# A change to a kernel

A Trainium2 kernel in raw Bass. Each change is traced through the code before it is run; then its result is given, and at the end why.

## The inputs

From the reference program:

~~~python
kernel_name = 'mk_recurrent_d1_jaxref_r8_1aa4d4'
_drawn_inputs = setup_inputs
def setup_inputs(seed: int=0):
    np.random.seed(seed)
    _w = jnp.asarray
    def _L0_attn_setup():
        import jax, jax.numpy as jnp
        import numpy as np
        DIM = 128
        DIM_HEADS = 128
        HEADS = 8
        DHEAD = DIM_HEADS // HEADS
        EPS = 1e-06
        def _l2norm(t, axis=-1):
            n = jnp.sqrt(jnp.sum(t * t, axis=axis, keepdims=True))
            return t / jnp.maximum(n, 1e-12)
        key = jax.random.key(seed)
        k1, k2, k3 = jax.random.split(key, 3)
        x = jax.random.normal(k1, (8, 512, DIM), dtype=jnp.float32)
        norm_weight = jnp.ones((DIM,), dtype=jnp.float32)
        w_qkv = jax.random.normal(k2, (3 * DIM_HEADS, DIM), dtype=jnp.float32) * (1.0 / np.sqrt(DIM))
        temperature = jnp.zeros((HEADS, 1, 1), dtype=jnp.float32)
        w_out = jax.random.normal(k3, (DIM, DIM_HEADS), dtype=jnp.float32) * (1.0 / np.sqrt(DIM_HEADS))
        return {'x': x, 'norm_weight': norm_weight, 'w_qkv': w_qkv, 'temperature': temperature, 'w_out': w_out}
    _L0_attn_in = _L0_attn_setup()
    def _L0_ffn_setup():
        import jax, jax.numpy as jnp
        import numpy as np
        B, S, D, E, F = (2, 256, 128, 8, 512)
        key = jax.random.key(seed)
        ks = jax.random.split(key, 4)
        return {'hidden_states': jax.random.normal(ks[0], (B, S, D), dtype=jnp.float32), 'Wr': jax.random.normal(ks[1], (D, E), dtype=jnp.float32) * (1.0 / np.sqrt(D)), 'W1': jax.random.normal(ks[2], (E, D, F), dtype=jnp.float32) * (1.0 / np.sqrt(D)), 'b1': jnp.zeros((E, F), dtype=jnp.float32), 'W2': jax.random.normal(ks[3], (E, F, D), dtype=jnp.float32) * (1.0 / np.sqrt(F)), 'b2': jnp.zeros((E, D), dtype=jnp.float32)}
    _L0_ffn_in = _L0_ffn_setup()
    _d = {'L0_attn_x': _L0_attn_in['x'], 'L0_attn_norm_weight': _L0_attn_in['norm_weight'], 'L0_attn_w_qkv': _L0_attn_in['w_qkv'], 'L0_attn_temperature': _L0_attn_in['temperature'], 'L0_attn_w_out': _L0_attn_in['w_out'], 'L0_ffn_Wr': _L0_ffn_in['Wr'], 'L0_ffn_W1': _L0_ffn_in['W1'], 'L0_ffn_b1': _L0_ffn_in['b1'], 'L0_ffn_W2': _L0_ffn_in['W2'], 'L0_ffn_b2': _L0_ffn_in['b2']}
    _x0 = _d['L0_attn_x']
    _d['L0_attn_x'] = jax.random.normal(jax.random.fold_in(jax.random.key(seed), 1), (2, 1024, 128), dtype=_x0.dtype)
    del _x0
    return _d
def setup_inputs(seed=0):
    import zlib
    import numpy as np
    out = dict(_drawn_inputs(seed))
    spreads = {'L0_attn_norm_weight': (1.0, 0.6),
     'L0_attn_temperature': (0.0, 2.0),
     'L0_ffn_b1': (0.0, 0.8),
     'L0_ffn_b2': (0.0, 0.8)}
    factors = {}
    for name, (base, spread) in spreads.items():
        noise = np.random.default_rng([zlib.crc32(name.encode()), seed]).standard_normal(out[name].shape)
        drawn = base * np.exp(spread * noise) if base else spread * noise
        out[name] = jnp.asarray(drawn.astype(out[name].dtype))
    for name, factor in factors.items():
        out[name] = (out[name] * factor).astype(out[name].dtype)
    return out
~~~

## The kernel

This version passes the check below. Parts that the changes do not touch are left out, as marked.

~~~python
from contextlib import ExitStack
import concourse.bass as bass
from concourse import mybir
F32 = mybir.dt.float32
F32R = mybir.dt.float32r
BF16 = mybir.dt.bfloat16
I32 = mybir.dt.int32
ALU = mybir.AluOpType
ACT = mybir.ActivationFunctionType
AX_X = mybir.AxisListType.X
At = bass.IndirectOffsetOnAxis
P = 128
NB = 2
NJ = 16
JB = NJ // NB
T = P * NJ
E = 8
F = 512
FC = F // P
NT = T // P + E - 1
DH = 16
SHIFT = 7
WARM_UP = 5
RING = 4
NORM_DVE = (2, 3, 4)
FLIGHT = 4
XT_RING = 6
EARLY = 2
MAT_TURN = 3
SHIFTED, RSTD, RA, RB, HALF_P = P, P + 1, P + 2, P + 3, P + 4
ROW = P + 8
LN_EPS = 1e-5
RMS_EPS = 1e-6
NORM_FLOOR = 1e-12
OUTSIDE = 1e30
SLOT_CUTS = (0, 5)
SLOTS_POOL = 14
BEFORE_RANK = 4
NOWHERE = 4 * T
def attention_of(turn):
    return [k for k in range(NT) if max(k + 1, MAT_TURN + k // 2) == turn]
def build(nc, x, norm_w, w_qkv, temperature, w_out, w_r, w1, b1, w2, b2, out):
    x_v = x.rearrange("b (p j) d -> b p j d", p=P)
    out_v = out.rearrange("b n d -> (b n) d")
    rows = nc.dram_tensor("token_rows", (T, ROW), F32).ap()
    rows_v = rows.rearrange("(b p j) r -> b p j r", b=NB, p=P)
    with ExitStack() as ctx:
        def sb(name, shape, dt=F32):
            return ctx.enter_context(nc.sbuf_tensor(name, shape, dt))
        def bank(name):
            return ctx.enter_context(nc.psum_tensor(name, [P, 512], F32))
        def sem(name):
            return ctx.enter_context(nc.semaphore(name))
# ... lines 54 to 56 left out
        before = sb("before", [P, P], BF16)
# ... lines 58 to 68 left out
        xe = sb("xe", [P, NJ, ROW])
# ... lines 70 to 81 left out
        shift = sb("shift", [P, 2, NJ])
        rs = sb("rs", [P, 2, NJ])
        rt = sb("rt", [P, 2, NJ])
        xr = sb("xr", [P, NJ, P])
# ... lines 86 to 91 left out
        below = sb("below", [P, NJ, E])
        expo = sb("expo", [P, NJ, E])
# ... lines 94 to 96 left out
        tiles_i = sb("tiles_i", [P, 2, E], I32)
# ... lines 98 to 107 left out
        token1 = sb("token1", [P, NT])
        from_row = sb("from_row", [P, NT], I32)
        to_row = sb("to_row", [P, NT], I32)
        et = sb("et", [P, NT, E - 1])
        ef = sb("ef", [P, NT])
        of_e = sb("of_e", [E, NT])
        e128_at = sb("e128_at", [1, NT], I32)
        e512_at = sb("e512_at", [1, NT], I32)
        b1t = sb("b1t", [P, FC, NT])
        wqkT = sb("wqkT", [P, 2 * P])
        woutT = sb("woutT", [P, P])
        gram = sb("gram", [P, NB, P])
        gw = sb("gw", [P, NB, 2 * P])
        prod = sb("prod", [P, NB, 2 * P])
# ... lines 122 to 136 left out
        xg = sb("xg", [P, NT, ROW])
# ... lines 138 to 142 left out
        w1r = [sb(f"w1r{i}", [P, F]) for i in range(RING)]
# ... lines 144 to 148 left out
        banks = [bank(f"bank{i}") for i in range(8)]
        hT_ps, xT_ps, y_ps, s_ps = banks[4:6], banks[6:8], (banks[0], banks[3]), banks[1:3]
        logits_ps = banks[4][:, 0:NJ * E].rearrange("p (j e) -> p j e", e=E)
        rank_ps = banks[5][:, 0:(NJ + 1) * E].rearrange("p (j e) -> p j e", e=E)
        wmean_ps, temp_ps = banks[6][:, 0:E], banks[6][:, E:E + 1]
        slots_ps = banks[6][:, 0:2 * NT].rearrange("p (g t) -> p g t", g=2)
        wT_ps = banks[7]
        gram_ps = banks[7][:, 0:NB * P].rearrange("p (b c) -> p b c", b=NB)
        gw_ps = banks[0][:, :].rearrange("p (b c) -> p b c", b=NB)
        sim_ps = banks[1][:, 0:NB * P].rearrange("p (b c) -> p b c", b=NB)
        norm_ps = banks[2][:, 0:NB * P + NB]
        b1_ps = banks[3][:, 0:FC * NT].rearrange("p (c t) -> p c t", c=FC)
        mid_ps = banks[3][:, 0:NB * P].rearrange("p (b c) -> p b c", b=NB)
        mat_ps = banks[2][:, 0:NB * P].rearrange("p (b c) -> p b c", b=NB)
        x_in = [sem(f"x_in{i}") for i in range(NJ // 4)]
        att_w_in = sem("att_w_in")
        wr_in = sem("wr_in")
        w1_in = [sem(f"w1_in{i}") for i in range(RING)]
        w2_in, b1_in, b2_in = sem("w2_in"), sem("b1_in"), sem("b2_in")
        rows_out = sem("rows_out")
        row_in = [sem(f"row_in{i}") for i in range(FLIGHT)]
        result_out = sem("result_out")
        pool_step, dve_step = sem("pool_step"), sem("dve_step")
        warm_ready, ident_ready, const_ready = sem("warm_ready"), sem("ident_ready"), sem("const_ready")
        var_ready, root_ready, rs_ready = sem("var_ready"), sem("root_ready"), sem("rs_ready")
        shift_ready = sem("shift_ready")
        wmean_done, wrc_ready, ln_ready = sem("wmean_done"), sem("wrc_ready"), sem("ln_ready")
        xT_tok_done, xT_tok_ready = sem("xT_tok_done"), sem("xT_tok_ready")
        xr_pool, xr_act = sem("xr_pool"), sem("xr_act")
        logits_done, below_ready, expo_ready = sem("logits_done"), sem("below_ready"), sem("expo_ready")
        chosen_ready, rank_done, tags_ready = sem("chosen_ready"), sem("rank_done"), sem("tags_ready")
        in_slot_ready, in_slot_pool, slots_done = sem("in_slot_ready"), sem("in_slot_pool"), sem("slots_done")
        ab_ready, in_tile_ready, id_tags_ready = sem("ab_ready"), sem("in_tile_ready"), sem("id_tags_ready")
        scalars_ready, from_ready, to_ready, tables_ready = (
            sem("scalars_ready"), sem("from_ready"), sem("to_ready"), sem("tables_ready"))
        b1t_done, b1t_ready = sem("b1t_done"), sem("b1t_ready")
        wT_done, wT_ready, temp_done = sem("wT_done"), sem("wT_ready"), sem("temp_done")
        gram_done, gram_ready, gw_done, gw_ready = sem("gram_done"), sem("gram_ready"), sem("gw_done"), sem("gw_ready")
        prod_ready, norm_done, n2_ready = sem("prod_ready"), sem("norm_done"), sem("n2_ready")
        nln_ready, nroot_ready, etemp_ready = sem("nln_ready"), sem("nroot_ready"), sem("etemp_ready")
        sim_ready, prob_ready, att_ready = sem("sim_ready"), sem("prob_ready"), sem("att_ready")
        mid_done, mid_ready, mat_done, mat_ready = sem("mid_done"), sem("mid_ready"), sem("mat_done"), sem("mat_ready")
        xn_ready, xT_done, xT_ready = sem("xn_ready"), sem("xT_done"), sem("xT_ready")
        xT_split, mat_split = sem("xT_split"), sem("mat_split")
        xT_early = sem("xT_early")
        xn_dve = sem("xn_dve")
        hT_done, gelu_ready = sem("hT_done"), sem("gelu_ready")
        s_done, s0_ready, s_ready = sem("s_done"), sem("s0_ready"), sem("s_ready")
        y_done, z_ready, tanh_ready = sem("y_done"), sem("z_ready"), sem("tanh_ready")
        q_done, u_done, o_ready = sem("q_done"), sem("u_done"), sem("o_ready")
        def need(eng, semaphore, value):
            if not isinstance(value, int) or value > 0:
                eng.wait_ge(semaphore, value)
        biases = b2s[:].rearrange("p e d -> p (e d)")
        w1_v = w1.rearrange("e d f -> (e d) f")
        def offsets(engine, table, most):
            return nc.values_load_multi_w_load_instructions(
                table[0:1, :], engines=[engine], min_val=0, max_val=most,
                skip_runtime_bounds_check_because="an expert is 0 to 7 by its construction")[1]
        block = ctx.enter_context(nc.Block())
        @block.sync
        def _(sp):
            for i in range(NJ // 4):
                j = i * 4 % JB
                sp.dma_start(xe[:, i * 4:(i + 1) * 4, 0:P], x_v[i * 4 // JB, :, j:j + 4, :]).then_inc(x_in[i], 16)
            sp.dma_start(wqkv[:], w_qkv.rearrange("(s o) c -> o s c", s=3)).then_inc(att_w_in, 16)
            sp.dma_start(wout[:], w_out).then_inc(att_w_in, 16)
            sp.dma_start(w2s[:].rearrange("f (e c d) -> f e c d", e=E, c=FC),
                         w2.rearrange("e (c f) d -> f e c d", c=FC)).then_inc(w2_in, 16)
            sp.dma_start(b1s[:], b1).then_inc(b1_in, 16)
            sp.dma_start(b2s[:], b2.partition_broadcast(P)).then_inc(b2_in, 16)
            sp.wait_ge(scalars_ready, 1)
            for b in range(NB):
                sp.dma_start(rows_v[b], xe[:, b * JB:(b + 1) * JB, :]).then_inc(rows_out, 16)
            sp.wait_ge(tables_ready, 1)
            row_off = offsets(mybir.EngineType.SP, e128_at, (E - 1) * P)
            for k in range(NT):
                need(sp, hT_done, k - RING + 1)
                sp.dma_start(w1r[k % RING][:], w1_v[bass.ds(row_off[k], P), :]).then_inc(w1_in[k % RING], 16)
        @block.gpsimd
        def _(pool):
            steps = [0]
            def link(ins):
                steps[0] += 1
                ins.then_inc(pool_step, 1)
                pool.wait_ge(pool_step, steps[0])
            g = nc.gpsimd
            g.memset(ones_bf[:], 1.0)
# ... lines 237 to 261 left out
            g.affine_select(out=hr, in_=ones[0:E, :].rearrange("p (h i) -> p h i", i=DH), compare_op=ALU.is_equal,
                            fill=0.0, base=0, pattern=[[-1, E], [0, DH]], channel_multiplier=1
                            ).then_inc(const_ready, 1)
            pool.wait_ge(rs_ready, 1)
            pool.wait_ge(shift_ready, 1)
            for j in range(0, NJ, 2):
                g.tensor_scalar(xr[:, j, :], xe[:, j, 0:P], rs[:, 1, j:j + 1], shift[:, 1, j:j + 1],
                                ALU.mult, ALU.add).then_inc(xr_pool, 1)
            pool.wait_ge(ab_ready, 1)
            for j in range(SLOTS_POOL, NJ):
                g.tensor_scalar(in_slot[:, j, :], slot_iota[:], ab_i[:, 1, j:j + 1], None, ALU.is_equal
                                ).then_inc(in_slot_pool, 1)
            pool.wait_ge(gw_ready, 1)
            for b in range(NB):
                g.tensor_tensor(prod[:, b, :], gw[:, b, :], wqkT[:], ALU.mult).then_inc(prod_ready, 1)
            pool.wait_ge(rows_out, 16 * NB)
            pool.wait_ge(from_ready, 1)
            for k in range(NT):
                if k >= FLIGHT:
                    pool.wait_ge(row_in[k % FLIGHT], 16 * (k // FLIGHT))
                g.indirect_dma_start(xg[:, k, :], None, rows, At(ap=from_row[:, k:k + 1], axis=0)
                                     ).then_inc(row_in[k % FLIGHT], 16)
            pool.wait_ge(to_ready, 1)
            for k in range(NT):
                pool.wait_ge(o_ready, k + 1)
                g.indirect_dma_start(out_v, At(ap=to_row[:, k:k + 1], axis=0), xg[:, k, 0:P], None,
                                     bounds_check=T - 1, oob_is_err=False).then_inc(result_out, 16)
            pool.wait_ge(result_out, 16 * NT)
        @block.vector
        def _(dve):
            v = nc.vector
            steps = [0]
            def link(ins):
                steps[0] += 1
                ins.then_inc(dve_step, 1)
                dve.wait_ge(dve_step, steps[0])
            def mark(ins):
                steps[0] += 1
                ins.then_inc(dve_step, 1)
                return steps[0]
            def after(count):
                dve.wait_ge(dve_step, count)
            for j in range(NJ):
                if j % 4 == 0:
                    dve.wait_ge(x_in[j // 4], 16)
                if j == 2:
                    dve.wait_ge(wmean_done, 1)
                    v.scalar_tensor_tensor(out=wrc[:], in0=wmean_ps, scalar=-1.0 / P, in1=wr[:],
                                           op0=ALU.mult, op1=ALU.add).then_inc(wrc_ready, 1)
                last = v.bn_stats(stats[:, j, :], xe[:, j, 0:P])
            link(last)
# ... lines 313 to 373 left out
            place_at = mark(v.tensor_tensor(place[:], rank_ps[:, 0:NJ, :], base[:].unsqueeze(1).to_broadcast([P, NJ, E]), ALU.add))
            after(et_at)
            et_at = mark(v.tensor_reduce(ef[:], et[:], AX_X, ALU.add))
            after(place_at)
            place_at = mark(v.tensor_tensor(place[:], place[:], chosen[:, 0:NJ, :], ALU.mult))
            after(et_at)
            v.tensor_scalar(e128_at[:], ef[0:1, :], float(P), None, ALU.mult)
            after(place_at)
            with nc.allow_low_precision(reason="sums of whole numbers below 2**24, and int32 holds them"):
                place_at = mark(v.tensor_reduce(pos_i[:], place[:], AX_X, ALU.add))
            v.tensor_scalar(e512_at[:], ef[0:1, :], float(F), None, ALU.mult)
            v.tensor_scalar(of_e[:], ef[0:E, :], own_e[:, 0:1], None, ALU.is_equal).then_inc(tables_ready, 1)
            after(place_at)
            v.tensor_scalar(ab_i[:, 0, :], pos_i[:], SHIFT, None, ALU.arith_shift_right)
            link(v.tensor_scalar(ab_i[:, 1, :], pos_i[:], P - 1, None, ALU.bitwise_and))
            v.tensor_copy(ab[:], ab_i[:]).then_inc(ab_ready, 1)
            dve.wait_ge(ab_ready, 1)
            v.tensor_tensor(in_tile[:], ab[:, 0, :].unsqueeze(2).to_broadcast([P, NJ, NT]),
                            tile_iota[:].unsqueeze(1).to_broadcast([P, NJ, NT]), ALU.is_equal).then_inc(in_tile_ready, 1)
            for lo, hi in zip(SLOT_CUTS, SLOT_CUTS[1:] + (SLOTS_POOL,)):
                v.tensor_tensor(in_slot[:, lo:hi, :], ab[:, 1, lo:hi].unsqueeze(2).to_broadcast([P, hi - lo, P]),
                                slot_iota[:].unsqueeze(1).to_broadcast([P, hi - lo, P]), ALU.is_equal
                                ).then_inc(in_slot_ready, 1)
                if lo == 0:
                    dve.wait_ge(in_tile_ready, 1)
                    v.tensor_tensor(tagged[:, :, 1, :], in_tile[:], id_j[:].unsqueeze(2).to_broadcast([P, NJ, NT]),
                                    ALU.mult).then_inc(tags_ready, 1)
            dve.wait_ge(slots_done, 1)
            link(v.tensor_copy(late[:], slots_ps[:, 1, :]))
            link(v.tensor_tensor(token1[:], late[:], slots_ps[:, 0, :], ALU.add))
            v.tensor_scalar(from_row[:], token1[:], -1.0, 0.0, ALU.add, ALU.max).then_inc(from_ready, 1)
            dve.wait_ge(norm_done, 1)
            v.tensor_scalar(n2[:], norm_ps, NORM_FLOOR * NORM_FLOOR, None, ALU.max).then_inc(n2_ready, 1)
            link(v.tensor_scalar(late[:], token1[:], 0.0, float(NOWHERE), ALU.is_equal, ALU.mult))
            link(v.tensor_tensor(token1[:], late[:], token1[:], ALU.add))
            v.tensor_scalar(to_row[:], token1[:], -1.0, None, ALU.add).then_inc(to_ready, 1)
            dve.wait_ge(n2_ready, 1)
            dve.wait_ge(nroot_ready, 1)
            link(v.scalar_tensor_tensor(out=nt_[:], in0=ni[:], scalar=-0.5, in1=ni[:], op0=ALU.mult, op1=ALU.mult))
# ... lines 413 to 420 left out
            link(v.tensor_tensor(sim[:], sim[:], head_gap[:].unsqueeze(1).to_broadcast([P, NB, P]), ALU.add))
            v.tensor_reduce(smin[:], sim[:], AX_X, ALU.min).then_inc(sim_ready, 1)
            dve.wait_ge(prob_ready, 1)
            link(v.reciprocal(pinv[:], psumA[:]))
# ... lines 425 to 427 left out
            def keep_xT(k):
                dve.wait_ge(xT_done, k + 1)
                need(dve, hT_done, k - XT_RING + 1)
                v.tensor_copy(xTs[k % XT_RING][:], xT_ps[k % 2][:, 0:P]).then_inc(xT_ready, 1)
            def normalise(k):
                dve.wait_ge(row_in[k % FLIGHT], 16 * (k // FLIGHT + 1))
                dve.wait_ge(xT_done, k - 1)
                v.tensor_scalar(xns[k % 2][:], xg[:, k, 0:P], xg[:, k, RSTD:RSTD + 1], xg[:, k, SHIFTED:SHIFTED + 1],
                                ALU.mult, ALU.add).then_inc(xn_dve, 1)
            def split_xT(k):
                if k < EARLY:
                    dve.wait_ge(xT_early, k + 1)
                else:
                    dve.wait_ge(xT_ready, k + 1 - EARLY)
                need(dve, s_done, k - RING + 1)
                kept, hi, lo = xTs[k % XT_RING], xT_hi[k % RING], xT_lo[k % RING]
                link(v.tensor_copy(hi[:], kept[:]))
                v.tensor_tensor(lo[:], kept[:], hi[:], ALU.subtract).then_inc(xT_split, 1)
            def attention(k):
                dve.wait_ge(s0_ready, k + 1)
                row = xg[:, bass.ds(k, 1), :].rearrange("p a r -> p (a r)")
                acc = sg[:, bass.ds(k, 1), :].rearrange("p a r -> p (a r)")
                v.scalar_tensor_tensor(out=acc, in0=s_ps[k % 2][:, P:2 * P], scalar=row[:, RB:RB + 1], in1=acc,
                                       op0=ALU.mult, op1=ALU.add).then_inc(s_ready, 1)
            def ffn_out(k, odd):
                dve.wait_ge(y_done, k + 1)
                v.tensor_tensor(zs[odd][:], y_ps[odd][:, 0:P], biases[:, bass.ds(b_off[k], P)], ALU.add).then_inc(z_ready, 1)
            def gate(k, odd):
                dve.wait_ge(tanh_ready, k + 1)
                need(dve, u_done, k - RING + 1)
                v.scalar_tensor_tensor(out=qs[k % RING][:], in0=th[odd][:], scalar=1.0, in1=zs[odd][:],
                                       op0=ALU.add, op1=ALU.mult).then_inc(q_done, 1)
            def times_attention(k):
                acc = sg[:, bass.ds(k, 1), :].rearrange("p a r -> p (a r)")
                dve.wait_ge(q_done, k + 1)
                dve.wait_ge(s_ready, k + 1)
                need(dve, o_ready, k)
                v.tensor_tensor(us[:], qs[k % RING][:], acc, ALU.mult).then_inc(u_done, 1)
            def add_x(k):
                row = xg[:, bass.ds(k, 1), :].rearrange("p a r -> p (a r)")
                dve.wait_ge(u_done, k + 1)
                v.tensor_tensor(row[:, 0:P], us[:], row[:, 0:P], ALU.add).then_inc(o_ready, 1)
            def turn(i, odd):
                def on(k):
                    return 0 <= k < NT
                if i + 3 in NORM_DVE:
                    normalise(i + 3)
                if EARLY <= i + 2 < NT:
                    keep_xT(i + 2)
                for k in attention_of(i - 1):
                    attention(k)
                if on(i - 2):
                    gate(i - 2, odd)
                for k in attention_of(i - 1):
                    times_attention(k)
                    add_x(k)
                for k in attention_of(i + 1):
                    split_xT(k)
                if on(i - 1):
                    ffn_out(i - 1, 1 - odd)
            dve.wait_ge(b2_in, 16)
            dve.wait_ge(tables_ready, 1)
            b_off = offsets(mybir.EngineType.DVE, e128_at, (E - 1) * P)
            normalise(2)
            turn(0, 0)
            turn(1, 1)
            dve.wait_ge(mat_ready, 1)
            link(v.tensor_copy(mat_hi[:], mat[:]))
            v.tensor_tensor(mat_lo[:], mat[:], mat_hi[:], ALU.subtract).then_inc(mat_split, 1)
            for i in range(2, NT + 2):
                turn(i, i % 2)
        @block.scalar
        def _(act):
# ... lines 501 to 505 left out
            for g4 in range(4):
                act.wait_ge(xT_tok_done, g4 + 1)
                a.activation(xT[:, g4 * F:(g4 + 1) * F], banks[g4][:], ACT.Copy).then_inc(xT_tok_ready, 1)
            act.wait_ge(var_ready, 1)
            a.activation(root[:], v12[:], ACT.Ln).then_inc(ln_ready, 1)
            act.wait_ge(ln_ready, 1)
            a.activation(root[:], root[:], ACT.Exp, scale=-0.5).then_inc(root_ready, 1)
            act.wait_ge(wT_done, 1)
            act.wait_ge(att_w_in, 64)
            a.activation(wqkT[:], wT_ps[:, 0:2 * P], ACT.Copy, scale=nw[:, 0:1])
            a.activation(woutT[:], wT_ps[:, 2 * P:3 * P], ACT.Copy).then_inc(wT_ready, 1)
            act.wait_ge(temp_done, 1)
            a.activation(etemp[:], temp_ps, ACT.Exp).then_inc(etemp_ready, 1)
            act.wait_ge(rs_ready, 1)
            act.wait_ge(shift_ready, 1)
            for j in range(1, NJ, 2):
                a.activation(xr[:, j, :], xe[:, j, 0:P], ACT.Identity, bias=shift[:, 1, j:j + 1],
                             scale=rs[:, 1, j:j + 1]).then_inc(xr_act, 1)
                if j == 3:
                    act.wait_ge(below_ready, 1)
                    a.activation(expo[:], below[:], ACT.Exp).then_inc(expo_ready, 1)
            act.wait_ge(gram_done, 1)
            a.activation(gram[:], gram_ps, ACT.Copy).then_inc(gram_ready, 1)
            act.wait_ge(gw_done, 1)
            a.activation(gw[:], gw_ps, ACT.Copy).then_inc(gw_ready, 1)
            act.wait_ge(in_tile_ready, 1)
            for b in range(NB):
                half = slice(b * JB, (b + 1) * JB)
                last = a.activation(tagged[:, half, 0, :], in_tile[:, half, :], ACT.Copy, scale=id_p[:, b:b + 1])
            last.then_inc(id_tags_ready, 1)
            act.wait_ge(n2_ready, 1)
            a.activation(ni[:], n2[:], ACT.Ln).then_inc(nln_ready, 1)
            act.wait_ge(nln_ready, 1)
            a.activation(ni[:], ni[:], ACT.Exp, scale=-0.5).then_inc(nroot_ready, 1)
            act.wait_ge(b1t_done, 1)
            a.activation(b1t[:], b1_ps, ACT.Copy).then_inc(b1t_ready, 1)
            def normalise(k, odd):
                act.wait_ge(row_in[k % FLIGHT], 16 * (k // FLIGHT + 1))
                need(act, xT_done, k - 1)
                a.activation(xns[odd][:], xg[:, k, 0:P], ACT.Identity, bias=xg[:, k, SHIFTED:SHIFTED + 1],
                             scale=xg[:, k, RSTD:RSTD + 1]).then_inc(xn_ready, 1)
            def attention(k):
                act.wait_ge(s_done, k + 1)
                a.activation(sg[:, bass.ds(k, 1), :].rearrange("p a r -> p (a r)"), s_ps[k % 2][:, 0:P], ACT.Copy,
                             scale=xg[:, bass.ds(k, 1), RA:RA + 1].rearrange("p a r -> p (a r)")
                             ).then_inc(s0_ready, 1)
            def gelu(k, odd, chunks):
                act.wait_ge(hT_done, k + 1)
                need(act, y_done, k - 1)
                for c in chunks:
                    last = a.activation(gs[odd][:, c * P:(c + 1) * P], hT_ps[odd][:, c * P:(c + 1) * P], ACT.Gelu,
                                        bias=b1t[:, c, k:k + 1])
                if c == FC - 1:
                    last.then_inc(gelu_ready, 1)
            def tanh(k, odd):
                act.wait_ge(z_ready, k + 1)
                need(act, q_done, k - 1)
                a.activation(th[odd][:], zs[odd][:], ACT.Tanh,
                             scale=xg[:, bass.ds(k, 1), HALF_P:HALF_P + 1].rearrange("p a r -> p (a r)")
                             ).then_inc(tanh_ready, 1)
            def turn(i, odd):
                def on(k):
                    return not isinstance(i, int) or 0 <= k < NT
                for k in attention_of(i - 1):
                    attention(k)
                if on(i + 3) and i + 3 not in NORM_DVE:
                    normalise(i + 3, 1 - odd)
                if on(i):
                    gelu(i, odd, range(FC // 2))
                if on(i - 2):
                    tanh(i - 2, odd)
                if on(i):
                    gelu(i, odd, range(FC // 2, FC))
            def keep_early(k):
                act.wait_ge(xT_done, k + 1)
                a.activation(xTs[k][:], xT_ps[k % 2][:, 0:P], ACT.Copy).then_inc(xT_early, 1)
            normalise(0, 0)
            normalise(1, 1)
            keep_early(0)
            keep_early(1)
            act.wait_ge(sim_ready, 1)
            for b in range(NB):
                last = a.activation(prob[:, b, :], sim[:, b, :], ACT.Exp, bias=smin[:, b:b + 1], scale=-1.0,
# ... lines 589 to 591 left out
            act.wait_ge(mid_done, 1)
            a.activation(mid[:], mid_ps, ACT.Copy).then_inc(mid_ready, 1)
            act.wait_ge(b1t_ready, 1)
            turn(0, 0)
# ... lines 596 to 601 left out
        def _(pe):
            t = nc.tensor
            pe.wait_ge(warm_ready, 1)
            def keep_warm(count, bank):
                for _ in range(count):
                    t.matmul(bank[:], ones_bf[:], warm_row[:], start=True, stop=True)
            keep_warm(5, banks[7])
            pe.wait_ge(ident_ready, 1)
            def transposes(g4):
                pe.wait_ge(x_in[g4], 16)
                for j in range(g4 * 4, g4 * 4 + 4):
                    last = t.transpose(banks[g4][:, (j % 4) * P:(j % 4 + 1) * P], xe[:, j, 0:P], ident[:])
                last.then_inc(xT_tok_done, 1)
            def logits(g4):
                pe.wait_ge(xT_tok_ready, g4 + 1)
                for j in range(g4 * 4, g4 * 4 + 4):
                    last = t.matmul(logits_ps[:, j, :], xT[:, j * P:(j + 1) * P], wrc[:], start=True, stop=True)
                if g4 == 3:
                    last.then_inc(logits_done, 1)
# ... lines 621 to 635 left out
            def grams(columns):
                for j in columns:
                    pe.wait_ge(xr_act if j % 2 else xr_pool, j // 2 + 1)
                    last = t.matmul(gram_ps[:, j // JB, :], xr[:, j, :], xr[:, j, :],
                                    start=(j % JB == 0), stop=(j % JB == JB - 1))
                if j == NJ - 1:
                    last.then_inc(gram_done, 1)
            pe.wait_ge(wT_ready, 1)
            grams(range(BEFORE_RANK))
            pe.wait_ge(chosen_ready, 1)
            t.matmul(rank_ps, before[:], chosen[:], start=True, stop=False, skip_group_check=True)
            for c in range(1, NJ + 1):
                last = t.matmul(rank_ps[:, c:, :], ones_bf[:], chosen[:, 0:NJ + 1 - c, :], start=False,
                                stop=(c == NJ), skip_group_check=True)
            last.then_inc(rank_done, 1)
            grams(range(BEFORE_RANK, NJ))
            pe.wait_ge(gram_ready, 1)
            for b in range(NB):
                done = t.matmul(gw_ps[:, b, :], gram[:, b, :], wqkT[:], start=True, stop=True)
            done.then_inc(gw_done, 1)
            pe.wait_ge(etemp_ready, 1)
            pe.wait_ge(tags_ready, 1)
            pe.wait_ge(id_tags_ready, 1)
            for j in range(NJ):
                if j == SLOT_CUTS[1]:
                    pe.wait_ge(gw_ready, 1)
                    for b in range(NB):
                        t.matmul(sim_ps[:, b, :], wqkT[:, 0:P], gw[:, b, P:2 * P], start=True, stop=True)
                if j in SLOT_CUTS:
                    pe.wait_ge(in_slot_ready, SLOT_CUTS.index(j) + 1)
                if j >= SLOTS_POOL:
                    pe.wait_ge(in_slot_pool, j - SLOTS_POOL + 1)
                last = t.matmul(slots_ps, in_slot[:, j, :], tagged[:, j, :, :], start=(j == 0), stop=(j == NJ - 1))
            last.then_inc(slots_done, 1)
            for b in range(NB):
                pe.wait_ge(prod_ready, b + 1)
                t.matmul(norm_ps[:, b * P:(b + 1) * P], ones[:], prod[:, b, P:2 * P], start=True, stop=True)
                last = t.matmul(norm_ps[:, NB * P + b:NB * P + b + 1], prod[:, b, 0:P], ones[:, 0:1],
                                start=True, stop=True)
            last.then_inc(norm_done, 1)
            pe.wait_ge(b1_in, 16)
            pe.wait_ge(tables_ready, 1)
            for c in range(FC):
                last = t.matmul(b1_ps[:, c, :], b1s[:, c * P:(c + 1) * P], of_e[:], start=True, stop=True)
            last.then_inc(b1t_done, 1)
            keep_warm(9, banks[5])
            def middle():
                pe.wait_ge(att_ready, 1)
                for b in range(NB):
                    last = t.matmul(mid_ps[:, b, :], att[:, b, :], woutT[:], start=True, stop=True)
                last.then_inc(mid_done, 1)
            def matrices():
                pe.wait_ge(mid_ready, 1)
                for b in range(NB):
                    last = t.matmul(mat_ps[:, b, :], wqkv[:, 2, :], mid[:, b, :], start=True, stop=True)
                last.then_inc(mat_done, 1)
            def wait_kept(k):
                if 0 <= k < EARLY:
                    pe.wait_ge(xT_early, k + 1)
                elif k >= EARLY:
                    pe.wait_ge(xT_ready, k + 1 - EARLY)
            def transpose_x(k, odd):
                if k in NORM_DVE:
                    pe.wait_ge(xn_dve, NORM_DVE.index(k) + 1)
                else:
                    pe.wait_ge(xn_ready, k + 1 - sum(n < k for n in NORM_DVE))
                wait_kept(k - 2)
                t.transpose(xT_ps[odd][:, 0:P], xns[odd][:], ident[:]).then_inc(xT_done, 1)
            def product1(k, odd):
                wait_kept(k)
                pe.wait_ge(w1_in[k % RING], 16 * (k // RING + 1))
                need(pe, gelu_ready, k - 1)
                for c in range(FC):
                    last = t.matmul(hT_ps[odd][:, c * P:(c + 1) * P], w1r[k % RING][:, c * P:(c + 1) * P],
                                    xTs[k % XT_RING][:], start=True, stop=True)
                last.then_inc(hT_done, 1)
            def attention(k):
                need(pe, s_ready, k - 1)
                pe.wait_ge(xT_split, k + 1)
                hi, lo = xT_hi[k % RING], xT_lo[k % RING]
                t.matmul(s_ps[k % 2][:, 0:NB * P], hi[:], mat_hi[:], start=True, stop=False)
                t.matmul(s_ps[k % 2][:, 0:NB * P], hi[:], mat_lo[:], start=False, stop=False)
                t.matmul(s_ps[k % 2][:, 0:NB * P], lo[:], mat_hi[:], start=False, stop=True).then_inc(s_done, 1)
            def product2(k, odd):
                pe.wait_ge(gelu_ready, k + 1)
                need(pe, z_ready, k - 1)
                for c in range(FC):
                    last = t.matmul(y_ps[odd][:, 0:P], gs[odd][:, c * P:(c + 1) * P], w2s[:, bass.ds(w_off[k] + c * P, P)],
                                    start=(c == 0), stop=(c == FC - 1))
                last.then_inc(y_done, 1)
            def turn(i, odd):
                def on(k):
                    return not isinstance(i, int) or 0 <= k < NT
                if on(i + 2):
                    transpose_x(i + 2, odd)
                if on(i + 1):
                    product1(i + 1, 1 - odd)
                for k in attention_of(i):
                    attention(k)
                if on(i - 1):
                    product2(i - 1, 1 - odd)
            pe.wait_ge(tables_ready, 1)
            w_off = offsets(mybir.EngineType.PE, e512_at, (E - 1) * F)
            turn(-2, 0)
            turn(-1, 1)
            product1(1, 1)
            middle()
            matrices()
            transpose_x(2, 0)
            pe.wait_ge(w2_in, 16)
# ... lines 746 to 749 left out
_INS = ['L0_attn_x', 'L0_attn_norm_weight', 'L0_attn_w_qkv', 'L0_attn_temperature', 'L0_attn_w_out',
        'L0_ffn_Wr', 'L0_ffn_W1', 'L0_ffn_b1', 'L0_ffn_W2', 'L0_ffn_b2']
_OUTS = [((2, 1024, 128), 'float32')]
def kernel(**inputs):
# ... lines 754 to 759 left out
    for name in _INS:
        a = _np.ascontiguousarray(inputs[name])
        arrays[f"in_{name}_dram"] = a
        args.append(nc.dram_tensor(f"in_{name}_dram", a.shape, _mybir.dt.from_np(a.dtype), kind="ExternalInput").ap())
    for i, (shape, dtype) in enumerate(_OUTS):
        dt = _mybir.dt.from_np(_np.dtype(dtype))
        args.append(nc.dram_tensor(f"out_{i}_dram", shape, dt, kind="ExternalOutput").ap())
# ... lines 767 to 771 left out
~~~

## The check

Each version is built for the chip and then run in the instruction-level simulator with its race detector on. The run must end, and the outputs must be finite and agree with the reference within bounds. A version can fail by a data race, a semaphore race, a deadlock, NaN or inf, wrong values, a read of memory that it has not written, or a refusal by the build. The simulator fills memory that was never written with NaN and refuses most reads of bytes that still belong to an earlier tile. The race detector takes semaphore waits and drains, with what follows from them, as order. Queue order serves between TensorE's matmuls and transposes, except in the row-tile case below; on another engine it does not order a compute instruction's write after an earlier compute instruction's read, whatever the distance. It also counts as data races, when nothing orders them, two engines on one PSUM bank and 32-partition quadrant, reads included; two matmuls from different row tiles of one tiling mode into one bank and quadrant; and two Pool instructions in which different Q7 cores both read or both write the same 16 partitions, the cores being counted from each operand's start partition. A wait on an engine's compute instruction covers its earlier compute instructions. Most reads of SBUF or PSUM bytes last written under another tensor's name are refused, padding included.

## Change 1, to the kernel above

~~~diff
--- before.py
+++ after.py
@@ -1,4 +1,4 @@
-from contextlib import ExitStack
+from contextlib import ExitStack, nullcontext
 import concourse.bass as bass
 from concourse import mybir
 F32 = mybir.dt.float32
@@ -17,6 +17,7 @@
 E = 8
 F = 512
 FC = F // P
+SURE = T // P + 1
 NT = T // P + E - 1
 DH = 16
 SHIFT = 7
@@ -34,8 +35,8 @@
 NORM_FLOOR = 1e-12
 OUTSIDE = 1e30
 SLOT_CUTS = (0, 5)
-SLOTS_POOL = 14
-BEFORE_RANK = 4
+SLOTS_POOL = 12
+BEFORE_RANK = 2
 NOWHERE = 4 * T
 def attention_of(turn):
     return [k for k in range(NT) if max(k + 1, MAT_TURN + k // 2) == turn]
@@ -111,8 +112,8 @@
         et = sb("et", [P, NT, E - 1])
         ef = sb("ef", [P, NT])
         of_e = sb("of_e", [E, NT])
-        e128_at = sb("e128_at", [1, NT], I32)
-        e512_at = sb("e512_at", [1, NT], I32)
+        e128_at = sb("e128_at", [1, NT + 1], I32)
+        e512_at = sb("e512_at", [1, NT + 1], I32)
         b1t = sb("b1t", [P, FC, NT])
         wqkT = sb("wqkT", [P, 2 * P])
         woutT = sb("woutT", [P, P])
@@ -153,7 +154,7 @@
         wmean_ps, temp_ps = banks[6][:, 0:E], banks[6][:, E:E + 1]
         slots_ps = banks[6][:, 0:2 * NT].rearrange("p (g t) -> p g t", g=2)
         wT_ps = banks[7]
-        gram_ps = banks[7][:, 0:NB * P].rearrange("p (b c) -> p b c", b=NB)
+        gram_ps = banks[3][:, 0:NB * P].rearrange("p (b c) -> p b c", b=NB)
         gw_ps = banks[0][:, :].rearrange("p (b c) -> p b c", b=NB)
         sim_ps = banks[1][:, 0:NB * P].rearrange("p (b c) -> p b c", b=NB)
         norm_ps = banks[2][:, 0:NB * P + NB]
@@ -184,7 +185,7 @@
         b1t_done, b1t_ready = sem("b1t_done"), sem("b1t_ready")
         wT_done, wT_ready, temp_done = sem("wT_done"), sem("wT_ready"), sem("temp_done")
         gram_done, gram_ready, gw_done, gw_ready = sem("gram_done"), sem("gram_ready"), sem("gw_done"), sem("gw_ready")
-        prod_ready, norm_done, n2_ready = sem("prod_ready"), sem("norm_done"), sem("n2_ready")
+        prod_pool, prod_dve, norm_done, n2_ready = sem("prod_pool"), sem("prod_dve"), sem("norm_done"), sem("n2_ready")
         nln_ready, nroot_ready, etemp_ready = sem("nln_ready"), sem("nroot_ready"), sem("etemp_ready")
         sim_ready, prob_ready, att_ready = sem("sim_ready"), sem("prob_ready"), sem("att_ready")
         mid_done, mid_ready, mat_done, mat_ready = sem("mid_done"), sem("mid_ready"), sem("mat_done"), sem("mat_ready")
@@ -205,6 +206,12 @@
             return nc.values_load_multi_w_load_instructions(
                 table[0:1, :], engines=[engine], min_val=0, max_val=most,
                 skip_runtime_bounds_check_because="an expert is 0 to 7 by its construction")[1]
+        def count_used(engine):
+            return nc.values_load_multi_w_load_instructions(
+                e128_at[0:1, NT:NT + 1], engines=[engine], min_val=0, max_val=NT,
+                skip_runtime_bounds_check_because="it is 16 to 23 by its construction")[1][0]
+        def if_used(eng, used, k):
+            return nullcontext() if k < SURE else eng.If(used > k)
         block = ctx.enter_context(nc.Block())
         @block.sync
         def _(sp):
@@ -223,8 +230,9 @@
             sp.wait_ge(tables_ready, 1)
             row_off = offsets(mybir.EngineType.SP, e128_at, (E - 1) * P)
             for k in range(NT):
-                need(sp, hT_done, k - RING + 1)
-                sp.dma_start(w1r[k % RING][:], w1_v[bass.ds(row_off[k], P), :]).then_inc(w1_in[k % RING], 16)
+                with if_used(sp, row_off[NT], k):
+                    need(sp, hT_done, k - RING + 1)
+                    sp.dma_start(w1r[k % RING][:], w1_v[bass.ds(row_off[k], P), :]).then_inc(w1_in[k % RING], 16)
         @block.gpsimd
         def _(pool):
             steps = [0]
@@ -272,8 +280,7 @@
                 g.tensor_scalar(in_slot[:, j, :], slot_iota[:], ab_i[:, 1, j:j + 1], None, ALU.is_equal
                                 ).then_inc(in_slot_pool, 1)
             pool.wait_ge(gw_ready, 1)
-            for b in range(NB):
-                g.tensor_tensor(prod[:, b, :], gw[:, b, :], wqkT[:], ALU.mult).then_inc(prod_ready, 1)
+            g.tensor_tensor(prod[:, 0, :], gw[:, 0, :], wqkT[:], ALU.mult).then_inc(prod_pool, 1)
             pool.wait_ge(rows_out, 16 * NB)
             pool.wait_ge(from_ready, 1)
             for k in range(NT):
@@ -282,11 +289,16 @@
                 g.indirect_dma_start(xg[:, k, :], None, rows, At(ap=from_row[:, k:k + 1], axis=0)
                                      ).then_inc(row_in[k % FLIGHT], 16)
             pool.wait_ge(to_ready, 1)
+            pool.wait_ge(tables_ready, 1)
+            used = count_used(mybir.EngineType.Pool)
             for k in range(NT):
-                pool.wait_ge(o_ready, k + 1)
-                g.indirect_dma_start(out_v, At(ap=to_row[:, k:k + 1], axis=0), xg[:, k, 0:P], None,
-                                     bounds_check=T - 1, oob_is_err=False).then_inc(result_out, 16)
-            pool.wait_ge(result_out, 16 * NT)
+                with if_used(pool, used, k):
+                    pool.wait_ge(o_ready, k + 1)
+                    g.indirect_dma_start(out_v, At(ap=to_row[:, k:k + 1], axis=0), xg[:, k, 0:P], None,
+                                         bounds_check=T - 1, oob_is_err=False).then_inc(result_out, 16)
+            for k in range(SURE - 1, NT):
+                with if_used(pool, used, k):
+                    pool.wait_ge(result_out, 16 * (k + 1))
         @block.vector
         def _(dve):
             v = nc.vector
@@ -377,11 +389,14 @@
             after(place_at)
             place_at = mark(v.tensor_tensor(place[:], place[:], chosen[:, 0:NJ, :], ALU.mult))
             after(et_at)
-            v.tensor_scalar(e128_at[:], ef[0:1, :], float(P), None, ALU.mult)
+            v.tensor_scalar(e128_at[:, 0:NT], ef[0:1, :], float(P), None, ALU.mult)
             after(place_at)
             with nc.allow_low_precision(reason="sums of whole numbers below 2**24, and int32 holds them"):
                 place_at = mark(v.tensor_reduce(pos_i[:], place[:], AX_X, ALU.add))
-            v.tensor_scalar(e512_at[:], ef[0:1, :], float(F), None, ALU.mult)
+            v.tensor_scalar(e512_at[:, 0:NT], ef[0:1, :], float(F), None, ALU.mult)
+            with nc.allow_low_precision(reason="a sum of small whole numbers, and int32 holds it"):
+                v.tensor_reduce(e128_at[:, NT:], tiles_i[0:1, 1, :], AX_X, ALU.add)
+                v.tensor_reduce(e512_at[:, NT:], tiles_i[0:1, 1, :], AX_X, ALU.add)
             v.tensor_scalar(of_e[:], ef[0:E, :], own_e[:, 0:1], None, ALU.is_equal).then_inc(tables_ready, 1)
             after(place_at)
             v.tensor_scalar(ab_i[:, 0, :], pos_i[:], SHIFT, None, ALU.arith_shift_right)
@@ -398,6 +413,8 @@
                     dve.wait_ge(in_tile_ready, 1)
                     v.tensor_tensor(tagged[:, :, 1, :], in_tile[:], id_j[:].unsqueeze(2).to_broadcast([P, NJ, NT]),
                                     ALU.mult).then_inc(tags_ready, 1)
+            dve.wait_ge(gw_ready, 1)
+            v.tensor_tensor(prod[:, 1, :], gw[:, 1, :], wqkT[:], ALU.mult).then_inc(prod_dve, 1)
             dve.wait_ge(slots_done, 1)
             link(v.tensor_copy(late[:], slots_ps[:, 1, :]))
             link(v.tensor_tensor(token1[:], late[:], slots_ps[:, 0, :], ALU.add))
@@ -473,21 +490,26 @@
                 if i + 3 in NORM_DVE:
                     normalise(i + 3)
                 if EARLY <= i + 2 < NT:
-                    keep_xT(i + 2)
-                for k in attention_of(i - 1):
-                    attention(k)
-                if on(i - 2):
-                    gate(i - 2, odd)
-                for k in attention_of(i - 1):
-                    times_attention(k)
-                    add_x(k)
+                    with if_used(dve, used, i + 2):
+                        keep_xT(i + 2)
+                with if_used(dve, used, i - 2):
+                    for k in attention_of(i - 1):
+                        attention(k)
+                    if on(i - 2):
+                        gate(i - 2, odd)
+                    for k in attention_of(i - 1):
+                        times_attention(k)
+                        add_x(k)
                 for k in attention_of(i + 1):
-                    split_xT(k)
+                    with if_used(dve, used, k):
+                        split_xT(k)
                 if on(i - 1):
-                    ffn_out(i - 1, 1 - odd)
+                    with if_used(dve, used, i - 1):
+                        ffn_out(i - 1, 1 - odd)
             dve.wait_ge(b2_in, 16)
             dve.wait_ge(tables_ready, 1)
             b_off = offsets(mybir.EngineType.DVE, e128_at, (E - 1) * P)
+            used = b_off[NT]
             normalise(2)
             turn(0, 0)
             turn(1, 1)
@@ -510,29 +532,29 @@
             a.activation(root[:], v12[:], ACT.Ln).then_inc(ln_ready, 1)
             act.wait_ge(ln_ready, 1)
             a.activation(root[:], root[:], ACT.Exp, scale=-0.5).then_inc(root_ready, 1)
+            act.wait_ge(rs_ready, 1)
+            act.wait_ge(shift_ready, 1)
+            for j in range(1, NJ, 2):
+                a.activation(xr[:, j, :], xe[:, j, 0:P], ACT.Identity, bias=shift[:, 1, j:j + 1],
+                             scale=rs[:, 1, j:j + 1]).then_inc(xr_act, 1)
+                if j == 9:
+                    act.wait_ge(below_ready, 1)
+                    a.activation(expo[:], below[:], ACT.Exp).then_inc(expo_ready, 1)
             act.wait_ge(wT_done, 1)
             act.wait_ge(att_w_in, 64)
             a.activation(wqkT[:], wT_ps[:, 0:2 * P], ACT.Copy, scale=nw[:, 0:1])
             a.activation(woutT[:], wT_ps[:, 2 * P:3 * P], ACT.Copy).then_inc(wT_ready, 1)
             act.wait_ge(temp_done, 1)
             a.activation(etemp[:], temp_ps, ACT.Exp).then_inc(etemp_ready, 1)
-            act.wait_ge(rs_ready, 1)
-            act.wait_ge(shift_ready, 1)
-            for j in range(1, NJ, 2):
-                a.activation(xr[:, j, :], xe[:, j, 0:P], ACT.Identity, bias=shift[:, 1, j:j + 1],
-                             scale=rs[:, 1, j:j + 1]).then_inc(xr_act, 1)
-                if j == 3:
-                    act.wait_ge(below_ready, 1)
-                    a.activation(expo[:], below[:], ACT.Exp).then_inc(expo_ready, 1)
             act.wait_ge(gram_done, 1)
             a.activation(gram[:], gram_ps, ACT.Copy).then_inc(gram_ready, 1)
-            act.wait_ge(gw_done, 1)
-            a.activation(gw[:], gw_ps, ACT.Copy).then_inc(gw_ready, 1)
             act.wait_ge(in_tile_ready, 1)
             for b in range(NB):
                 half = slice(b * JB, (b + 1) * JB)
                 last = a.activation(tagged[:, half, 0, :], in_tile[:, half, :], ACT.Copy, scale=id_p[:, b:b + 1])
             last.then_inc(id_tags_ready, 1)
+            act.wait_ge(gw_done, 1)
+            a.activation(gw[:], gw_ps, ACT.Copy).then_inc(gw_ready, 1)
             act.wait_ge(n2_ready, 1)
             a.activation(ni[:], n2[:], ACT.Ln).then_inc(nln_ready, 1)
             act.wait_ge(nln_ready, 1)
@@ -565,20 +587,27 @@
                              ).then_inc(tanh_ready, 1)
             def turn(i, odd):
                 def on(k):
-                    return not isinstance(i, int) or 0 <= k < NT
+                    return 0 <= k < NT
                 for k in attention_of(i - 1):
-                    attention(k)
+                    with if_used(act, used, k):
+                        attention(k)
                 if on(i + 3) and i + 3 not in NORM_DVE:
-                    normalise(i + 3, 1 - odd)
+                    with if_used(act, used, i + 3):
+                        normalise(i + 3, 1 - odd)
                 if on(i):
-                    gelu(i, odd, range(FC // 2))
+                    with if_used(act, used, i):
+                        gelu(i, odd, range(FC // 2))
                 if on(i - 2):
-                    tanh(i - 2, odd)
+                    with if_used(act, used, i - 2):
+                        tanh(i - 2, odd)
                 if on(i):
-                    gelu(i, odd, range(FC // 2, FC))
+                    with if_used(act, used, i):
+                        gelu(i, odd, range(FC // 2, FC))
             def keep_early(k):
                 act.wait_ge(xT_done, k + 1)
                 a.activation(xTs[k][:], xT_ps[k % 2][:, 0:P], ACT.Copy).then_inc(xT_early, 1)
+            act.wait_ge(tables_ready, 1)
+            used = count_used(mybir.EngineType.Activation)
             normalise(0, 0)
             normalise(1, 1)
             keep_early(0)
@@ -640,7 +669,7 @@
                                     start=(j % JB == 0), stop=(j % JB == JB - 1))
                 if j == NJ - 1:
                     last.then_inc(gram_done, 1)
-            pe.wait_ge(wT_ready, 1)
+            keep_warm(1, banks[0])
             grams(range(BEFORE_RANK))
             pe.wait_ge(chosen_ready, 1)
             t.matmul(rank_ps, before[:], chosen[:], start=True, stop=False, skip_group_check=True)
@@ -649,6 +678,7 @@
                                 stop=(c == NJ), skip_group_check=True)
             last.then_inc(rank_done, 1)
             grams(range(BEFORE_RANK, NJ))
+            pe.wait_ge(wT_ready, 1)
             pe.wait_ge(gram_ready, 1)
             for b in range(NB):
                 done = t.matmul(gw_ps[:, b, :], gram[:, b, :], wqkT[:], start=True, stop=True)
@@ -668,7 +698,7 @@
                 last = t.matmul(slots_ps, in_slot[:, j, :], tagged[:, j, :, :], start=(j == 0), stop=(j == NJ - 1))
             last.then_inc(slots_done, 1)
             for b in range(NB):
-                pe.wait_ge(prod_ready, b + 1)
+                pe.wait_ge((prod_pool, prod_dve)[b], 1)
                 t.matmul(norm_ps[:, b * P:(b + 1) * P], ones[:], prod[:, b, P:2 * P], start=True, stop=True)
                 last = t.matmul(norm_ps[:, NB * P + b:NB * P + b + 1], prod[:, b, 0:P], ones[:, 0:1],
                                 start=True, stop=True)
@@ -725,17 +755,21 @@
                 last.then_inc(y_done, 1)
             def turn(i, odd):
                 def on(k):
-                    return not isinstance(i, int) or 0 <= k < NT
+                    return 0 <= k < NT
                 if on(i + 2):
-                    transpose_x(i + 2, odd)
+                    with if_used(pe, used, i + 2):
+                        transpose_x(i + 2, odd)
                 if on(i + 1):
-                    product1(i + 1, 1 - odd)
-                for k in attention_of(i):
-                    attention(k)
-                if on(i - 1):
-                    product2(i - 1, 1 - odd)
+                    with if_used(pe, used, i + 1):
+                        product1(i + 1, 1 - odd)
+                with if_used(pe, used, i - 1):
+                    for k in attention_of(i):
+                        attention(k)
+                    if on(i - 1):
+                        product2(i - 1, 1 - odd)
             pe.wait_ge(tables_ready, 1)
             w_off = offsets(mybir.EngineType.PE, e512_at, (E - 1) * F)
+            used = w_off[NT]
             turn(-2, 0)
             turn(-1, 1)
             product1(1, 1)
~~~

### Trace

1. Diff in order.
- `nullcontext`, `SURE = 17`; `SLOTS_POOL` 14 to 12; `BEFORE_RANK` 4 to 2.
- `e128_at`, `e512_at` grow to NT + 1 = 24 columns.
- `gram_ps` goes from bank 7 to bank 3.
- `prod_ready` splits into `prod_pool`, `prod_dve`.
- `count_used` and `if_used` are new; SP's w1 loads are gated.
- Pool does `prod[:, 0]` only; the scatter and the `result_out` waits are gated.
- Vector writes column NT of both tables from `tiles_i[0:1, 1, :]`, does `prod[:, 1]`, and gates its turns.
- Scalar does `xr` before `wqkT`/`woutT`/`etemp`, `expo` after j = 9, tags before `gw`; its turns are gated after a `tables_ready` wait.
- PE gets one warm matmul on bank 0, moves `wT_ready` to just before `gw`, takes the new prod waits and gates its turns.

2. Slots. Vector's cuts become (0,5) and (5,12); Pool does j = 12, 13, 14, 15. PE waits `in_slot_ready` 1 at j = 0 and 2 at j = 5, then `in_slot_pool >= j - 12 + 1`, which is 1, 2, 3, 4. Pool increments four times. All 16 columns are written once.

3. Bank 3. Does the Gram accumulation meet another user? `transposes(3)` writes bank 3 and Scalar copies it, incrementing `xT_tok_ready` to 4. `logits(3)` waits for 4. The calls of `logits` sit in left-out lines 621 to 635, ahead of `def grams`; the printed `chosen_ready` wait after the first grams is consistent with logits already issued. The next users are `b1_ps`, issued after PE's `gram_ready` wait, and `mid_ps`, reached through later waits. `b1_ps` to `mid_ps` is closed by Scalar's order: `b1t` is copied before `prob`, whose `prob_ready` leads to `att_ready`. Vector reads no view of bank 3 in this interval in the printed code.

4. Accumulation flags. Group b = 0 is j 0 to 7, with start at j = 0; b = 1 starts at j = 8. The PSUM page of the Trainium skill says that `first_mm` clears the bits of the whole bank in the quadrants written, not the data. At j = 8 group 0 is complete, so only its bits go. The rank matmuls between j = 1 and j = 2 are in bank 5. The Gram sums survive.

5. Bank 0 warm matmul. Scalar's read of bank 0 is covered by `xT_tok_ready >= 1`, taken by `logits(0)`. The next writer is `gw_ps` with start=True, by the same engine in order. Nothing reads the warm values.

6. Moving `wT_ready`. It guarded bank 7's reuse and `wqkT`. Grams no longer touch bank 7. The first `wqkT` reader on PE is `gw`, behind the moved wait; `woutT` is read in `middle`, later. The next printed writer of bank 7 is the transpose into `xT_ps[1]`, much later than that wait. Pool and Vector read `wqkT` after `gw_ready`, a later Scalar instruction than the `wqkT` copy, so covered.

7. Could the new Scalar order cycle? Scalar now needs rs and shift, then at j = 9 `below_ready`, before wT. PE needs for grams(0,1) only `xr_pool` 1 and `xr_act` 1. Then `chosen_ready` needs logits, already issued; `expo` needs `below`, hence logits too. After rank, grams to j = 15 need `xr_act` 8 and `xr_pool` 8; Scalar reaches 8 once expo is done. Next `wT_ready`: Scalar waits `wT_done` and `temp_done`, whose increments are in left-out PE lines ahead of grams. Those hidden lines cannot be checked for another Scalar wait; the printed `wT_ready` and `etemp_ready` waits both stand after them. No cycle among printed waits.

8. Scalar then: `gram`, wait `in_tile_ready`, tags, wait `gw_done`, `gw`. `in_tile` needs `pos_i` from `rank_done`, issued by PE before the remaining grams. Vector waits `gw_ready` only after all in_slot and tags. PE's slots wait `tags_ready` and `id_tags_ready`, and `gw_ready` at j = 5; `gw_done` is issued earlier. Vector's `slots_done` wait follows its own prod. The chain is acyclic. Scalar reads `temp_ps` in bank 6 later than before, but PE waits `etemp_ready` before `slots_ps` in bank 6.

9. Prod. Pool writes `prod[:, 0]`, Vector `prod[:, 1]`; PE takes `(prod_pool, prod_dve)[b]` at 1. Each has one increment. No consumer of `prod_ready` remains in printed code. Both instructions have SBUF inputs starting at partition 0.

10. The count. Is `tiles_i[:, 1, :]` the tiles per expert, and written earlier? Its writer is in left-out lines 313 to 373. The stated sum, 16 to 23, matches ceilings of eight counts totalling 2048. `ef` follows tile boundaries and is waited through `after(et_at)`, which puts a tile computation before the reduce, but the meaning of row 1 cannot be read. Both reduces write int32 [1,1] under `allow_low_precision`, with inputs 8 wide. They precede `of_e`, whose increment `tables_ready` covers them; Vector runs as a strict FIFO. The scaled writes now use `[:, 0:NT]`, so column NT keeps the count in both tables. Every loader waits `tables_ready`; index 23 exists, and 23 is under both maxima.

11. Gating with used = 16. k = 16 runs unconditionally on all engines, since `k < SURE`. It is an empty tile: `from_row` is 0, and `to_row` is about 4T, skipped by the bounds check. `of_e` and offsets exist for it. Last result wait: 16*17, and 17 scatters ran. With used = 19, k = 17 and 18 run everywhere, and waits of 288 and 304 match 19 scatters.

12. Do the grouped gates match? `attention_of(turn)`: k = 4 gives max(5,5) = 5; from there k = turn - 1. Vector at i = 19: `attention_of(18)` = [17], gate(17), under `if_used(17)`. PE at i = 18: attention(17) and product2(17), under `if_used(17)`. Split at i = 17: `attention_of(18)` = [17], gated by k. Early turns, such as attention k = 0, 1 at turn 3, lie below SURE. The last, i = 24, gives k = 22. No gate covers a mixed set.

13. Are waits satisfiable across skipped tiles? Every wait for tile k names counts from k or earlier: `hT_done, k - 3`, `xT_ready, k - 1`, `o_ready, k`. Used tiles are a prefix, so none needs a skipped increment. For k = 17, `xn_ready` needs 18 - 3 = 15; Scalar normalised 0, 1, 5 to 17, which is 15.

14. Gathers stay ungated. For k = 22 Pool waits `row_in[2] >= 80`, the five gathers 2, 6, 10, 14, 18. Skipped tiles' gathers may have no final consumer wait. They write `xg` columns that nobody else touches, and no later increment on that semaphore competes with a wait. No race follows.

15. Names. `used` is set before `turn(0, 0)` on Vector and `turn(-2, 0)` on PE; on Scalar before `normalise(0, 0)`. The simplified `on` takes integers, which the `attention_of` comparison already implies. Two table loaders hold one more value, 24 against 23; no printed line gives the register limit, and `If` on an engine is likewise unseen.

16. Weighing: no printed path gives a fault. The riskiest new access is the read of `tiles_i[0:1, 1, :]` as the count, ordered by the `after(et_at)` chain but with an unseen writer; next is bank 3, closed by the `xT_tok_ready` and `gram_ready` waits. Remaining doubt is the builder's handling of conditionals and registers. The forecast is a pass.

Verdict before the run: it passes the check (chance of passing: 79 in 100).

### Result

The version failed with a semaphore race.

~~~text
SemaphoreRace: Pool (I-532) waits for semaphore $118 result_out >= 272, which can be met by Pool (I-417) (incremented it to 16), Pool (I-421) (incremented it to 32), Pool (I-425) (incremented it to 48), Pool (I-429) (incremented it to 64), Pool (I-433) (incremented it to 80), Pool (I-437) (incremented it to 96), Pool (I-441) (incremented it to 112), Pool (I-445) (incremented it to 128), Pool (I-449) (incremented it to 144), Pool (I-453) (incremented it to 160), Pool (I-457) (incremented it to 176), Pool (I-461) (incremented it to 192), Pool (I-465) (incremented it to 208), Pool (I-469) (incremented it to 224), Pool (I-473) (incremented it to 240), Pool (I-477) (incremented it to 256), Pool (I-481) (incremented it to 272) and also by Pool (I-425) (incremented it to 48), Pool (I-429) (incremented it to 64), Pool (I-433) (incremented it to 80), Pool (I-437) (incremented it to 96), Pool (I-4
~~~

## Trying a fix

The message says that Pool's wait `result_out >= 272` can be met by seventeen scatters, I-417 to I-481, and also by a set that starts at I-425 and omits I-417 and I-421; the rest is cut. The trailing loop `for k in range(SURE - 1, NT)` sets this off: its first wait is 16 * 17 = 272, but it stands after the whole scatter loop. With `used` above 17, scatters of tiles 17 onward are already issued and also add 16 each. They are ordered neither after that wait nor after the seventeen counted increments. Omitting two counted scatters needs at least two later ones. A repair can keep later scatters behind each partial wait. Waiting for 16 * (k + 1) directly after scatter k, from k = SURE - 1, does so using the existing condition. The printed `row_in` and `w1_in` waits do order their reuse.

~~~diff
--- before.py
+++ after.py
@@ -297,7 +297,6 @@
                     g.indirect_dma_start(out_v, At(ap=to_row[:, k:k + 1], axis=0), xg[:, k, 0:P], None,
                                          bounds_check=T - 1, oob_is_err=False).then_inc(result_out, 16)
-            for k in range(SURE - 1, NT):
-                with if_used(pool, used, k):
-                    pool.wait_ge(result_out, 16 * (k + 1))
+                    if k >= SURE - 1:
+                        pool.wait_ge(result_out, 16 * (k + 1))
         @block.vector
         def _(dve):
~~~

At 272 only the first seventeen scatters exist, so all seventeen must have completed. Each later used tile adds one scatter and is drained before the next, and the last wait covers the exact total. No producer of `o_ready` needs `result_out`, so the earlier waits bring no cycle. The remaining risk is a second fault behind this message, in the conditionals, or the gathers of unused tiles that lack a final consumer wait. A pass is more likely. Chance of passing: 86 in 100.

The patched version passed the check.

The run confirms that with each tail wait inside the scatter loop the semaphore race is gone. It does not test the chip, where the patched version was not run. The patch adds more order than needed: from tile 17 on, a scatter cannot start until all earlier ones have landed, so their overlap is given up. The ungated gathers of unused tiles remain; those among the last four gathers whose tiles are unused have no explicit wait of their own.

## Why change 1 failed

A wait for at least a count is sound where an increment outside the count comes after the wait, or after the increments counted. That is the check's semaphore-race rule. The original's `pool.wait_ge(result_out, 16 * NT)` asked for the full sum, so nothing was left outside it.

On a chip the failing code does no harm here: only further waits follow 272, and the last executed one asks for the full sum.

The trace in hindsight. Step 11 went wrong: "waits of 288 and 304 match 19 scatters". Only 304 is the full sum there; 288 falls short of it, and the step did not test the 272 wait in that same case, where it runs first with all 19 scatters already issued. It matched the waits against the tiles by number, though the issue loop ends before the wait loop begins.

Step 14 asked about competing increments for `row_in`, where `FLIGHT` semaphores and a wait before each reuse keep one gather in flight each. The same question was not put to `result_out`. Step 16 therefore ranked the wrong risks, and its "no printed path gives a fault" is false under the check: the scatter loop and the wait loop are both printed. Step 15 miscounts without effect on the result: `offsets` is called by three engines (SP, Vector and PE), so three table loads, not two, hold 24 values. The counts in steps 2, 12 and 13 hold on recount.

To carry over. When one final wait on a semaphore shared by in-flight DMAs becomes a ladder of conditional waits, check each rung against every increment already issued, since a rung below the full sum can be met by different completions. Then see what follows that rung to tell a chip fault from a checker objection.
